# A change to a kernel

A Trainium2 kernel in Tile. Each change is traced through the code before it is run; then its result is given, and at the end why.

## The inputs

The reference program's inputs, by name, type and shape:

~~~text
L0_attn_x: float32 [2, 4096, 256]
L0_attn_sin: float32 [1024, 16]
L0_attn_cos: float32 [1024, 16]
L0_attn_decay: float32 [16, 2, 1]
L0_attn_Wq: float32 [256, 256]
L0_attn_Wv: float32 [256, 256]
L0_attn_Wo: float32 [256, 256]
L0_attn_Wg: float32 [256, 256]
L0_attn_ln_g: float32 [256]
L0_attn_ln_b: float32 [256]
L0_ffn_gate_W: float32 [256, 8]
L0_ffn_W1: float32 [8, 256, 512]
L0_ffn_b1: float32 [8, 512]
L0_ffn_W2: float32 [8, 512, 256]
L0_ffn_b2: float32 [8, 256]
~~~

## The kernel

This version passes the check below.

~~~python
from contextlib import ExitStack
import concourse.bass as bass
import concourse.tile as tile
from concourse import mybir
from concourse.bass import ds, ts
from concourse.masks import make_identity
from concourse._compat import with_exitstack
FP = mybir.dt.float32
I32 = mybir.dt.int32
AF = mybir.ActivationFunctionType
ALU = mybir.AluOpType
AX = mybir.AxisListType
P = 128
TB = 512
NT = TB // P
SL = 256
EPS = 1e-5
FEW = 5
LAG = 5
ENG = mybir.EngineType
IN_ORDER = {ENG.PE, ENG.DVE, ENG.Activation, ENG.SP}
SYNC = mybir.DependencyInfo(mybir.DependencyClass.Sync, mybir.DependencyReason.DATA)
GROUPS = (12, 4)
@with_exitstack
def kernel_body(
    ctx: ExitStack,
    tc: tile.TileContext,
    x: bass.AP,
    decay: bass.AP,
    wqT: bass.AP,
    wvT: bass.AP,
    wgT: bass.AP,
    woT: bass.AP,
    ln_g: bass.AP,
    ln_b: bass.AP,
    gate_w: bass.AP,
    w1: bass.AP,
    b1: bass.AP,
    w2: bass.AP,
    b2: bass.AP,
    out: bass.AP,
):
    nc = tc.nc
    B, L, D = x.shape
    H = decay.shape[0]
    E, _, F = w1.shape
    NC = D // P
    NF = F // P
    NB = B * L // TB
    BPS = L // TB
    DH = D // H
    assert sum(GROUPS) == NB
    xb = x.rearrange("b (n t p) d -> (b n) p t d", t=NT, p=P)
    ob = out.rearrange("b (n t p) d -> (b n) p t d", t=NT, p=P)
    const = ctx.enter_context(tc.tile_pool(name="const", bufs=1))
    ctx.enter_context(tc.manual_schedule(engines=IN_ORDER))
    work = ctx.enter_context(tc.tile_pool(name="work", bufs=2))
    small = ctx.enter_context(tc.tile_pool(name="small", bufs=2))
    slot = ctx.enter_context(tc.tile_pool(name="slot", bufs=2))
    ROW = D + 8
    KEPT = NC * F + D + NF + 1
    dram = ctx.enter_context(tc.tile_pool(name="dram", bufs=1, space=bass.MemoryType.DRAM))
    ps_a = ctx.enter_context(tc.tile_pool(name="ps_a", bufs=3, space=bass.MemoryType.PSUM))
    ps_y = ctx.enter_context(tc.tile_pool(name="ps_y", bufs=2, space=bass.MemoryType.PSUM))
    ps_s = ctx.enter_context(tc.tile_pool(name="ps_s", bufs=3, space=bass.MemoryType.PSUM))
    lam_col = const.tile([P, NC], FP, tag="lam_col", name="lam_col")
    x_tiles = {}
    WIDE = 5
    wide_done = []
    def wide_tile(name):
        wide_done.append(False)
        t = work.tile([P, NT, D], FP, tag="x", name=name, bufs=WIDE)
        return t, len(wide_done) - 1
    def wide_is_free():
        return wide_done[-WIDE]
    def load_x(i):
        t, k = wide_tile(f"x_{i}")
        nc.sync.dma_start(out=t, in_=xb[i])
        x_tiles[i] = t, k
    def load_square(name, w):
        t = const.tile([P, NC, D], FP, tag=name, name=name)
        nc.sync.dma_start(out=t, in_=w.rearrange("(c p) o -> p c o", p=P))
        return t
    load_x(0)
    lam_row = const.tile([1, H], FP, tag="lam_row", name="lam_row")
    nc.sync.dma_start(out=lam_row, in_=decay[:, 1, :].rearrange("h x -> x h"))
    wv_sb = load_square("wv_sb", wvT)
    wg_sb = load_square("wg_sb", wgT)
    wq_sb = load_square("wq_sb", wqT)
    lng_sb = const.tile([P, NC], FP, tag="lng", name="lng_sb")
    nc.sync.dma_start(out=lng_sb, in_=ln_g)
    lnb_sb = const.tile([P, NC], FP, tag="lnb", name="lnb_sb")
    nc.sync.dma_start(out=lnb_sb, in_=ln_b)
    wo_sb = load_square("wo_sb", woT)
    gw_sb = const.tile([P, NC, E], FP, tag="gw", name="gw_sb")
    nc.sync.dma_start(out=gw_sb, in_=gate_w.rearrange("(c p) e -> p c e", p=P))
    ident = const.tile([P, P], FP, tag="ident", name="ident")
    make_identity(nc, ident)
    ones = const.tile([P, P], FP, tag="ones", name="ones")
    nc.vector.memset(ones, 1.0)
    tri = const.tile([P, P], FP, tag="tri", name="tri")
    nc.gpsimd.memset(tri, 0.0)
    nc.gpsimd.affine_select(
        out=tri, in_=tri, compare_op=ALU.is_gt, fill=-1.0, base=0,
        pattern=[[1, P]], channel_multiplier=-1,
    )
    lam_ch = const.tile([1, H, DH], FP, tag="lam_ch", name="lam_ch")
    nc.vector.tensor_copy(lam_ch, lam_row.unsqueeze(2).broadcast_to([1, H, DH]))
    eps_sb = const.tile([P, 1], FP, tag="eps", name="eps_sb")
    nc.vector.memset(eps_sb, EPS)
    half_neg = const.tile([P, NT, 1], FP, tag="half_neg", name="half_neg")
    nc.vector.memset(half_neg, -0.5)
    rank_sb = const.tile([P, NT, E], FP, tag="rank", name="rank_sb")
    for e in range(E):
        nc.vector.memset(rank_sb[:, :, e : e + 1], float(E - e))
    within = const.tile([P, E, NT + 1], FP, tag="within", name="within")
    nc.vector.memset(within, 1.0)
    nc.vector.memset(within[:, :, 0:1], 0.0)
    takes = []
    for k in range(2):
        takes.append(const.tile([P, E, NT + 1], FP, tag=f"take_{k}", name=f"take_{k}"))
        nc.vector.memset(takes[k][:, :, NT:], 0.0)
    load_x(1)
    load_x(2)
    kept = const.tile([P, E, KEPT], FP, tag="kept", name="kept")
    w2_sb = const.tile([P, E, NF, D], FP, tag="w2_sb", name="w2_sb")
    for e in range(E):
        nc.vector.memset(kept[:, e, KEPT - 1 :], float(E - e))
    def keep(e, after):
        dma = nc.sync.dma_start(
            out=w2_sb[:, e, :, :], in_=w2[e].rearrange("(c p) d -> p c d", p=P)
        )
        if after is not None:
            tc.add_manual_dep(dma.ins, after, SYNC, reason="not all at once")
        at = 0
        for src, n in (
            (w1[e].rearrange("(c p) f -> p c f", p=P), NC),
            (b2[e : e + 1].partition_broadcast(P), 1),
            (b1[:, ts(e, NF)].unsqueeze(1), 1),
        ):
            size = n * src.shape[-1]
            nc.sync.dma_start(
                out=kept[:, e, at : at + size].rearrange("p (c f) -> p c f", c=n), in_=src
            )
            at += size
    MAXS = 21
    m_tab = const.tile([1, MAXS, E], FP, tag="m_tab", name="m_tab")
    nc.gpsimd.iota(m_tab, [[1, MAXS], [0, E]], base=0, channel_multiplier=0,
                   allow_small_or_imprecise_dtypes=True)
    row_tab = const.tile([1, 2, MAXS, E], FP, tag="row_tab", name="row_tab")
    nc.gpsimd.iota(row_tab[:, 1], [[0, MAXS], [1, E]], base=0, channel_multiplier=0,
                   allow_small_or_imprecise_dtypes=True)
    m_rows = const.tile([1, 4, E], FP, tag="m_rows", name="m_rows")
    nc.vector.tensor_scalar_mul(m_rows, m_tab[:, :4, :], float(SL))
    NONE = 2 * TB * max(GROUPS)
    zeros = const.tile([P, 1, D], FP, tag="zeros", name="zeros")
    nc.gpsimd.memset(zeros, 0.0)
    none = const.tile([P, 2 * E - 1, ROW - D], FP, tag="none", name="none")
    nc.gpsimd.iota(none, [[P, 2 * E - 1], [0, ROW - D]], base=NONE, channel_multiplier=1,
                   allow_small_or_imprecise_dtypes=True)
    nc.gpsimd.memset(none[:, :, 1:2], 0.0)
    def put_none(rows, k, n):
        rows = rows.rearrange("(n p) d -> p n d", p=P)
        return (
            nc.gpsimd.dma_start(out=rows[:, :, :D], in_=zeros.broadcast_to([P, n, D])),
            nc.gpsimd.dma_start(out=rows[:, :, D:], in_=none[:, k : k + n, :]),
        )
    no_rows = dram.tile([E * P, ROW], FP, tag="no_rows", name="no_rows")
    number = const.tile([P, NT, ROW - D], FP, tag="number", name="number")
    nc.gpsimd.iota(number, [[2 * P, NT], [0, ROW - D]], base=0, channel_multiplier=2,
                   allow_small_or_imprecise_dtypes=True)
    class Group:
        def __init__(self, k, n_blocks):
            self.k, self.n_blocks = k, n_blocks
            self.full = max(0, 4 * n_blocks - 7)
            self.rest = 8 * n_blocks + 7 - 2 * self.full
            assert self.rest <= MAXS
            self.cap = n_blocks * TB + P
            self.dump = E * self.cap
            rows = self.dump + (E - 1) * P
            self.xs = dram.tile([rows, ROW], FP, tag=f"xs_{k}", name=f"xs_{k}")
            self.ys = dram.tile(
                [NONE + (2 * E - 1) * P, D], FP, tag=f"ys_{k}", name=f"ys_{k}"
            )
            self.first = const.tile([P, E], FP, tag=f"first_{k}", name=f"first_{k}")
            nc.gpsimd.iota(self.first, [[self.cap, E]], base=0, channel_multiplier=0,
                           allow_small_or_imprecise_dtypes=True)
            self.base = self.first
            self.taken = const.tile([1, E], FP, tag=f"taken_{k}", name=f"taken_{k}")
            nc.vector.memset(self.taken, 0.0)
            self.filled = []
            self.stored = []
            self.dumps = const.tile([1, MAXS, 1], FP, tag=f"dumps_{k}", name=f"dumps_{k}")
            nc.vector.tensor_scalar(
                self.dumps, m_tab[:, :, 0:1], float(E - 1 - self.rest), 0.0, ALU.add, ALU.max
            )
            nc.vector.tensor_scalar(
                self.dumps, self.dumps, float(P), float(self.dump), ALU.mult, ALU.add
            )
            self.off = const.tile([1, MAXS, E], FP, tag=f"off_{k}", name=f"off_{k}")
            nc.vector.scalar_tensor_tensor(
                self.off, m_tab, float(P), self.dumps.broadcast_to([1, MAXS, E]),
                ALU.mult, ALU.subtract,
            )
        def put(self, dma, filled=None):
            key = f"xs_{self.k}"
            tc.declare_no_dep(dma.ins, group=key, reason="rows of their own")
            tc.add_to_no_dep_group(key, dma.ins)
            (self.filled if filled is None else filled).append(dma.ins.name)
        def put_none(self, row, e):
            self.put(nc.gpsimd.dma_start(out=self.xs[ds(row, P), :], in_=no_rows[ts(e, P), :]))
        def get(self, dma, writers):
            tc.add_to_no_dep_group(f"xs_{self.k}", dma.ins)
            for name in writers:
                tc.add_manual_dep(dma.ins, name, SYNC, reason="rows written before")
        def store(self, dma):
            key = f"ys_{self.k}"
            tc.declare_no_dep(dma.ins, group=key, reason="rows of their own")
            tc.add_to_no_dep_group(key, dma.ins)
            self.stored.append(dma.ins.name)
    groups = [Group(k, n) for k, n in enumerate(GROUPS)]
    def put_nones(after):
        for dma in put_none(no_rows, 0, E):
            tc.add_manual_dep(dma.ins, after, SYNC, reason="weights come first")
        for gr in groups:
            for dma in put_none(gr.xs[gr.dump :, :], E, E - 1):
                tc.add_manual_dep(dma.ins, after, SYNC, reason="weights come first")
                gr.put(dma)
    place = {}
    for gr in groups:
        for j in range(gr.n_blocks):
            place[len(place)] = (gr, j)
    def rstd_of(var, name, last=False):
        n = var.shape[1]
        r = small.tile([P, n, 1], FP, tag="rstd", name=f"rstd_{name}", bufs=6)
        if last:
            nc.scalar.activation(r, var, AF.Sqrt, bias=eps_sb)
            nc.vector.reciprocal(r, r)
            return r
        nc.vector.tensor_scalar_add(r, var, EPS)
        nc.gpsimd.tensor_tensor(r, r, half_neg[:, :n, :], ALU.pow)
        return r
    def row_stats(src, name):
        mv = small.tile([P, NT, 2], FP, tag="mv", name=f"mv_{name}")
        for t in range(NT):
            st = small.tile([P, 6], FP, tag="bnst", name=f"bnst_{name}_{t}", bufs=4)
            nc.vector.bn_stats(st, src(t))
            nc.vector.bn_aggr(mv[:, t, :], st)
        return mv
    def normalise(dst, src, mv, r, name):
        less = small.tile([P, 2, 1], FP, tag="less2", name=f"less_{name}")
        nc.vector.scalar_tensor_tensor(
            less, mv[:, 2:, 0:1], -1.0, r[:, 2:, :], ALU.mult, ALU.mult
        )
        for t in range(2):
            nc.vector.tensor_scalar(
                dst[:, t, :], src(t), mv[:, t, 0:1], r[:, t, :], ALU.subtract, ALU.mult
            )
        for t in range(2, NT):
            nc.scalar.activation(
                dst[:, t, :], src(t), AF.Identity, bias=less[:, t - 2, :], scale=r[:, t, :]
            )
    def columns_of(src, dst, name):
        for c in range(NC):
            pt = ps_a.tile([P, TB], FP, tag="pa", name=f"pt_{name}_{c}")
            for t in range(NT):
                nc.tensor.transpose(pt[:, ts(t, P)], src[:, t, ts(c, P)], ident)
            nc.scalar.copy(dst[:, c, :], pt)
    def project(w, xT, o, name):
        ps = ps_a.tile([P, TB], FP, tag="pa", name=name)
        for c in range(NC):
            last = nc.tensor.matmul(
                ps, w[:, c, ts(o, P)], xT[:, c, :], start=(c == 0), stop=(c == NC - 1)
            )
        projected[0] = last.ins.name
        return ps
    projected = [None]
    states = {}
    x1s = {}
    slots = []
    def attention(i):
        x_t, x_k = x_tiles.pop(i)
        xT = work.tile([P, NC, TB], FP, tag="xT", name=f"xT_{i}", bufs=1)
        columns_of(x_t, xT, f"x_{i}")
        yield
        state = work.tile([P, NC, TB], FP, tag="state", name=f"state_{i}")
        for o in range(NC):
            v_ps = project(wv_sb, xT, o, f"v_{i}_{o}")
            first = i % BPS == 0
            nc.vector.tensor_tensor_scan(
                state[:, o, :],
                lam_col[:, o : o + 1].broadcast_to([P, TB]),
                v_ps,
                0.0 if first else states[i - 1][:, o, TB - 1 : TB],
                ALU.mult,
                ALU.add,
            )
        states[i] = state
        yield
        gate = work.tile([P, NC, TB], FP, tag="gate", name=f"gate_{i}")
        for o in range(NC):
            g_ps = project(wg_sb, xT, o, f"g_{i}_{o}")
            nc.scalar.activation(gate[:, o, :], g_ps, AF.Tanh, scale=0.5)
            nc.vector.scalar_tensor_tensor(
                gate[:, o, :], gate[:, o, :], 1.0, g_ps, ALU.add, ALU.mult
            )
        yield
        y = work.tile([P, NC, TB], FP, tag="y", name=f"y_{i}", bufs=1)
        for o in range(NC):
            q_ps = project(wq_sb, xT, o, f"q_{i}_{o}")
            nc.vector.tensor_tensor(y[:, o, :], q_ps, state[:, o, :], ALU.mult)
        yield
        yn = work.tile([P, NT, D], FP, tag="y", name=f"yn_{i}", bufs=1)
        yt = []
        for t2 in range(NT // 2):
            pt = ps_y.tile([P, 2, D], FP, tag="py", name=f"yt_{i}_{t2}")
            for u in range(2):
                for c in range(NC):
                    nc.tensor.transpose(
                        pt[:, u, ts(c, P)], y[:, c, ts(2 * t2 + u, P)], ident
                    )
            yt.append(pt)
        mv = row_stats(lambda t: yt[t // 2][:, t % 2, :], f"y{i}")
        r = rstd_of(mv[:, :, 1:2], f"y{i}")
        yield
        normalise(yn, lambda t: yt[t // 2][:, t % 2, :], mv, r, f"y{i}")
        yield
        yg = work.tile([P, NC, TB], FP, tag="yg", name=f"yg_{i}", bufs=1)
        for c in range(NC):
            pt = ps_a.tile([P, TB], FP, tag="pa", name=f"yc_{i}_{c}")
            for t in range(NT):
                nc.tensor.transpose(pt[:, ts(t, P)], yn[:, t, ts(c, P)], ident)
            nc.scalar.activation(
                yg[:, c, :], pt, AF.Identity,
                bias=lnb_sb[:, c : c + 1], scale=lng_sb[:, c : c + 1],
            )
            nc.vector.tensor_tensor(yg[:, c, :], yg[:, c, :], gate[:, c, :], ALU.mult)
        yield
        rr = work.tile([P, NT, ROW], FP, tag="x1", name=f"x1_{i}", bufs=3)
        nc.vector.tensor_scalar_add(rr[:, :, D:], number, float(2 * TB * place[i][1]))
        for t2 in range(NT // 2):
            o_ps = ps_a.tile([P, 2, D], FP, tag="pa", name=f"ao_{i}_{t2}")
            for u in range(2):
                for c in range(NC):
                    nc.tensor.matmul(
                        o_ps[:, u, :], yg[:, c, ts(2 * t2 + u, P)], wo_sb[:, c, :],
                        start=(c == 0), stop=(c == NC - 1),
                    )
            nc.vector.tensor_tensor(
                rr[:, 2 * t2 : 2 * t2 + 2, :D], o_ps, x_t[:, 2 * t2 : 2 * t2 + 2, :], ALU.add
            )
        wide_done[x_k] = True
        x1 = rr
        mv = row_stats(lambda t: rr[:, t, :D], f"a{i}")
        r = rstd_of(mv[:, :, 1:2], f"a{i}")
        yield
        normalise(x1[:, :, :D], lambda t: rr[:, t, :D], mv, r, f"a{i}")
        x1s[i] = x1
        yield
        x1T = work.tile([P, NC, TB], FP, tag="x1T", name=f"x1T_{i}", bufs=1)
        columns_of(x1, x1T, f"x1_{i}")
        yield
        lg_ps = ps_y.tile([P, NT, E], FP, tag="py", name=f"lg_{i}")
        for t in range(NT):
            for c in range(NC):
                nc.tensor.matmul(
                    lg_ps[:, t, :], x1T[:, c, ts(t, P)], gw_sb[:, c, :],
                    start=(c == 0), stop=(c == NC - 1),
                )
        def stat(name):
            return small.tile([P, NT, 1], FP, tag=name, name=f"{name}_{i}")
        def row(name):
            return small.tile([P, NT, E], FP, tag=name, name=f"{name}_{i}")
        def wide(s):
            return s.broadcast_to([P, NT, E])
        m = stat("m")
        nc.vector.tensor_reduce(m, lg_ps, AX.X, ALU.max)
        less = small.tile([P, NT, E + 1], FP, tag="less_lg", name=f"less_lg_{i}")
        nc.vector.tensor_tensor(less[:, :, :E], lg_ps, wide(m), ALU.subtract)
        hot = small.tile([P, 2, NT, E], FP, tag="hot", name=f"hot_{i}")
        eq = row("eq")
        nc.vector.scalar_tensor_tensor(
            eq, less[:, :, :E], 0.0, rank_sb, ALU.is_equal, ALU.mult
        )
        first = x1[:, :, D + 1 : D + 2]
        nc.vector.tensor_reduce(first, eq, AX.X, ALU.max)
        nc.vector.tensor_tensor(hot[:, 0], eq, wide(first), ALU.is_equal)
        rest = row("rest")
        nc.vector.scalar_tensor_tensor(
            rest, hot[:, 0], -3.0e38, less[:, :, :E], ALU.mult, ALU.add
        )
        nc.vector.tensor_reduce(less[:, :, E:], rest, AX.X, ALU.max)
        g = small.tile([P, NT, E + 1], FP, tag="g", name=f"g_{i}")
        nc.scalar.activation(g, less, AF.Exp)
        eq2 = row("eq2")
        nc.vector.tensor_tensor(eq2, rest, wide(less[:, :, E:]), ALU.is_equal)
        nc.vector.tensor_tensor(eq2, eq2, rank_sb, ALU.mult)
        best = stat("best")
        nc.vector.tensor_reduce(best, eq2, AX.X, ALU.max)
        nc.vector.tensor_tensor(hot[:, 1], eq2, wide(best), ALU.is_equal)
        gr, j = place[i]
        taken = takes[i % 2]
        nc.vector.tensor_tensor(
            taken[:, :, :NT].rearrange("p e t -> p t e"), hot[:, 0], hot[:, 1], ALU.add
        )
        upto = small.tile([P, E * (NT + 1)], FP, tag="upto", name=f"upto_{i}")
        nc.vector.tensor_tensor_scan(
            upto, within.rearrange("p e t -> p (e t)"), taken.rearrange("p e t -> p (e t)"),
            0.0, ALU.mult, ALU.add,
        )
        den = stat("den")
        nc.vector.tensor_reduce(den, g[:, :, :E], AX.X, ALU.add)
        nc.vector.scalar_tensor_tensor(den, den, 1e-8, g[:, :, E:], ALU.mult, ALU.add)
        nc.vector.tensor_scalar_add(den, den, 1.0)
        nc.vector.reciprocal(den, den)
        second = x1[:, :, D + 3 : D + 4]
        nc.vector.tensor_tensor(second, g[:, :, E:], den, ALU.mult)
        nc.vector.tensor_tensor(x1[:, :, D + 2 : D + 3], den, second, ALU.subtract)
        yield
        n_ps = ps_y.tile([P, E, NT + 1], FP, tag="py", name=f"n_{i}")
        nc.tensor.matmul(n_ps, ones, upto, start=True, stop=False)
        nc.tensor.matmul(
            n_ps, tri, taken.rearrange("p e t -> p (e t)"), start=False, stop=True
        )
        at = row("at")
        nc.vector.tensor_tensor(
            at, n_ps[:, :, :NT].rearrange("p e t -> p t e"),
            gr.base.unsqueeze(1).broadcast_to([P, NT, E]), ALU.add,
        )
        base = small.tile([P, E], FP, tag=f"base", name=f"base_{i}")
        nc.vector.tensor_tensor(base, n_ps[:, :, NT], gr.base, ALU.add)
        gr.base = base
        nc.vector.tensor_tensor(
            hot, hot, at.unsqueeze(1).broadcast_to([P, 2, NT, E]), ALU.mult
        )
        pos = small.tile([P, 2, NT, 1], I32, tag="pos", name=f"pos_{i}", bufs=3)
        with nc.allow_low_precision(reason="row numbers are whole and below 2 ** 24"):
            nc.vector.tensor_reduce(
                pos.rearrange("p k t o -> p (k t) o"), hot.rearrange("p k t e -> p (k t) e"),
                AX.X, ALU.add,
            )
        filled = gr.filled
        def scatter(t):
            for k in range(2):
                dma = nc.gpsimd.indirect_dma_start(
                    out=gr.xs,
                    out_offset=bass.IndirectOffsetOnAxis(ap=pos[:, k, t, :], axis=0),
                    in_=x1s[i][:, t, :],
                    in_offset=None,
                )
                gr.put(dma, filled)
                if paced[0] is not None:
                    tc.add_manual_dep(dma.ins, paced[0], SYNC, reason="not all at once")
        to_scatter.extend((scatter, t, filled) for t in range(NT))
        schedule(gr, j)
        if i < FEW or j == gr.n_blocks - 1:
            scatter_all()
        yield
    to_scatter = []
    paced = [None]
    def scatter_some():
        if to_scatter:
            scatter, t, _ = to_scatter.pop(0)
            scatter(t)
    def scatter_all():
        paced[0] = None
        while to_scatter:
            scatter_some()
    def schedule(gr, j):
        n = max(0, 4 * (j + 1) - 7) - max(0, 4 * j - 7)
        plan_slots(gr, f"{gr.k}_{j}", n, False)
        if j == gr.n_blocks - 1:
            ends = small.tile([1, E], I32, tag="s_ends", name=f"ends_{gr.k}")
            nc.vector.tensor_copy(ends, gr.base[:1, :])
            for e in range(E):
                row = nc.values_load(
                    ends[:, e : e + 1], engines=[ENG.Pool],
                    min_val=e * gr.cap, max_val=(e + 1) * gr.cap - P,
                )
                gr.put_none(row, e)
            plan_slots(gr, f"{gr.k}_rest", gr.rest, True)
    def plan_slots(gr, name, n, rest):
        if n == 0:
            return
        size = P if rest else SL
        def vec(tag, dtype=FP):
            return small.tile([1, E], dtype, tag=f"s_{tag}", name=f"{tag}_{name}")
        def tab(tag):
            return small.tile([1, MAXS, E], FP, tag=f"s_{tag}", name=f"{tag}_{name}")[:, :n, :]
        def wide(v):
            return v.unsqueeze(1).broadcast_to([1, n, E])
        gone = vec("gone")
        nc.vector.scalar_tensor_tensor(
            gone, gr.taken, float(P), gr.first[:1, :], ALU.mult, ALU.add
        )
        rows = vec("rows", I32)
        nc.vector.scalar_tensor_tensor(
            rows, gr.base[:1, :], float(size - 1 if rest else 0), gone, ALU.add, ALU.subtract
        )
        full = vec("full", I32)
        nc.vector.tensor_single_scalar(
            full, rows, size.bit_length() - 1, ALU.logical_shift_right
        )
        upto = vec("upto")
        nc.vector.tensor_tensor_scan(upto, ones[:1, :E], full, 0.0, ALU.mult, ALU.add)
        below = vec("below")
        nc.vector.tensor_tensor(below, upto, full, ALU.subtract)
        got = tab("got")
        nc.vector.tensor_tensor(got, wide(below), m_tab[:, :n, :], ALU.is_le)
        past = tab("past")
        nc.vector.tensor_tensor(past, wide(upto), m_tab[:, :n, :], ALU.is_le)
        nc.vector.tensor_tensor(got, got, past, ALU.subtract)
        row = vec("row")
        nc.vector.scalar_tensor_tensor(row, below, -float(size), gone, ALU.mult, ALU.add)
        if not rest:
            took = vec("take")
            nc.vector.tensor_reduce(took, got.rearrange("x m e -> x e m"), AX.X, ALU.add)
            nc.vector.scalar_tensor_tensor(
                gr.taken, took, float(size // P), gr.taken, ALU.mult, ALU.add
            )
        off = gr.off if rest else m_rows
        nc.vector.tensor_tensor(row_tab[:, 0, :n, :], wide(row), off[:, :n, :], ALU.add)
        both = small.tile([1, 2, MAXS, E], FP, tag="s_both", name=f"both_{name}", bufs=1)[:, :, :n, :]
        nc.vector.tensor_tensor(
            both, row_tab[:, :, :n, :], got.unsqueeze(1).broadcast_to([1, 2, n, E]), ALU.mult
        )
        plan = small.tile([1, 2, MAXS, 1], I32, tag="s_plan", name=f"plan_{name}", bufs=5)
        with nc.allow_low_precision(reason="row and expert numbers"):
            nc.vector.tensor_reduce(plan[:, :, :n, :], both, AX.X, ALU.add)
        if rest:
            nc.vector.tensor_tensor(
                plan[:, 0, :n, :], plan[:, 0, :n, :], gr.dumps[:, :n, :], ALU.add
            )
        for m in range(n):
            slots.append((gr, f"{name}_{m}", plan, m, size, gr.filled))
        gr.filled = []
    def load_slot(s):
        gr, name, plan, m, size, writers = s
        row = nc.values_load(
            plan[0:1, 0, m, :], engines=[ENG.SP],
            min_val=0, max_val=gr.dump + (E - 1) * P - size,
        )
        xg = slot.tile([P, SL // P, ROW], FP, tag="xg", name=f"xg_{name}", bufs=4)
        xg = xg[:, : size // P, :]
        gr.get(
            nc.sync.dma_start(
                out=xg, in_=gr.xs[ds(row, size), :].rearrange("(p t) d -> p t d", p=P),
            ),
            writers,
        )
        return gr, name, plan, m, size, xg
    def slot_weights(s):
        gr, name, plan, m, size, xg = s
        e = nc.values_load(
            plan[0:1, 1, m, :], engines=[ENG.Activation], min_val=0, max_val=E - 1
        )
        w1_t = slot.tile([P, 1, NC * F], FP, tag="w1", name=f"w1_{name}", bufs=3)
        nc.scalar.copy(w1_t, kept[:, ds(e, 1), : NC * F])
        wb = slot.tile([P, 1, KEPT - NC * F], FP, tag="wb", name=f"wb_{name}", bufs=4)
        nc.scalar.copy(wb, kept[:, ds(e, 1), NC * F :])
        w1_t = w1_t[:, 0, :].rearrange("p (c f) -> p c f", c=NC)
        return gr, name, plan, m, size, xg, w1_t, wb[:, 0, :]
    def slot_columns(s):
        gr, name, plan, m, size, xg, w1_t, wb = s
        xgT = slot.tile([P, NC, SL], FP, tag="xgT", name=f"xgT_{name}")[:, :, :size]
        pt = ps_s.tile([P, NC, SL], FP, tag="ps", name=f"xt_{name}")[:, :, :size]
        for c in range(NC):
            for t in range(size // P):
                nc.tensor.transpose(pt[:, c, ts(t, P)], xg[:, t, ts(c, P)], ident)
        nc.scalar.copy(xgT, pt)
        return gr, name, plan, m, size, xg, xgT, w1_t, wb
    def slot_first(s):
        gr, name, plan, m, size, xg, xgT, w1_t, wb = s
        b1_t = wb[:, D : D + NF]
        hT = slot.tile([P, NF, SL], FP, tag="hT", name=f"hT_{name}")[:, :, :size]
        per = TB // size
        for f0 in range(0, NF, per):
            ph = ps_s.tile([P, per, size], FP, tag="ps", name=f"ph_{name}_{f0}")
            for u in range(per):
                for c in range(NC):
                    nc.tensor.matmul(
                        ph[:, u, :], w1_t[:, c, ts(f0 + u, P)], xgT[:, c, :],
                        start=(c == 0), stop=(c == NC - 1),
                    )
            for u in range(per):
                f = f0 + u
                nc.scalar.activation(
                    hT[:, f, :], ph[:, u, :], AF.Relu, bias=b1_t[:, f : f + 1]
                )
        return gr, name, plan, m, size, xg, hT, wb
    def slot_second(s):
        gr, name, plan, m, size, xg, hT, wb = s
        n_t = size // P
        b2_t = wb[:, :D].unsqueeze(1)
        e = nc.values_load(plan[0:1, 1, m, :], engines=[ENG.PE], min_val=0, max_val=E - 1)
        y = slot.tile([P, SL // P, D], FP, tag="ysl", name=f"ysl_{name}", bufs=4)[:, :n_t, :]
        po = ps_s.tile([P, SL // P, D], FP, tag="ps", name=f"po_{name}")[:, :n_t, :]
        for t in range(n_t):
            for f in range(NF):
                nc.tensor.matmul(
                    po[:, t, :], hT[:, f, ts(t, P)], w2_sb[:, ds(e, 1), f, :],
                    start=(f == 0), stop=(f == NF - 1),
                )
        weight = slot.tile([P, SL // P, 1], FP, tag="weight", name=f"weight_{name}")[:, :n_t, :]
        to = slot.tile([P, SL // P, 1], I32, tag="to", name=f"to_{name}", bufs=4)[:, :n_t, :]
        mine = wb[:, D + NF :]
        nc.vector.scalar_tensor_tensor(
            to, xg[:, :, D + 1 : D + 2], mine, xg[:, :, D : D + 1], ALU.is_equal, ALU.add
        )
        nc.vector.scalar_tensor_tensor(
            weight, xg[:, :, D + 1 : D + 2], mine, xg[:, :, D + 2 : D + 3],
            ALU.is_equal, ALU.mult,
        )
        nc.vector.tensor_tensor(weight, weight, xg[:, :, D + 3 : D + 4], ALU.add)
        nc.vector.tensor_tensor(y, po, b2_t.broadcast_to([P, n_t, D]), ALU.add)
        for t in range(n_t):
            last = nc.vector.scalar_tensor_tensor(
                y[:, t, :], y[:, t, :], weight[:, t, :], xg[:, t, :D], ALU.mult, ALU.add
            )
        paced[0] = last.ins.name
        return gr, size, to, y
    def store_slot(s):
        gr, size, to, y = s
        for t in range(size // P):
            gr.store(nc.gpsimd.indirect_dma_start(
                out=gr.ys,
                out_offset=bass.IndirectOffsetOnAxis(ap=to[:, t, :], axis=0),
                in_=y[:, t, :],
                in_offset=None,
            ))
        left[gr.k] -= size // P
        if left[gr.k] == 0:
            to_load.extend((i, h) for i in place if place[i][0] is gr for h in range(HT))
    HT = NT // 2
    def load_sum(i, h):
        gr, j = place[i]
        if wide_is_free():
            y2, k = wide_tile(f"y2_{i}_{h}")
            y2 = y2.rearrange("p (t k) d -> p t k d", k=2)
        else:
            y2, k = work.tile([P, NT, ROW], FP, tag="x1", name=f"y2_{i}_{h}", bufs=3), None
            y2 = y2.rearrange("p t d -> p (t d)")[:, : NT * D]
            y2 = y2.rearrange("p (t k d) -> p t k d", k=2, d=D)
        dma = nc.sync.dma_start(
            out=y2,
            in_=gr.ys[ts(2 * j + h, TB), :].rearrange("(t p k) d -> p t k d", t=HT, p=P),
        )
        for name in gr.stored:
            tc.add_manual_dep(dma.ins, name, SYNC, reason="rows stored before")
        to_weigh.extend((i, h, t, y2, k) for t in range(HT))
        came.extend([clock[0]] * HT)
    def weigh(i, h, t, y2, k):
        if t == 0:
            stats[i, h] = small.tile([P, HT, 2], FP, tag="mvf", name=f"mvf_{i}_{h}", bufs=WIDE + 1)
        z = y2[:, t, 0, :]
        nc.vector.tensor_tensor(z, z, y2[:, t, 1, :], ALU.add)
        st = small.tile([P, 6], FP, tag="bnst", name=f"bnst_f{i}_{h}_{t}", bufs=4)
        nc.vector.bn_stats(st, z)
        nc.vector.bn_aggr(stats[i, h][:, t, :], st)
        if t == HT - 1:
            to_scale.append((i, h, y2, k))
    def scale_of(i, h, y2, k):
        r = rstd_of(stats[i, h][:, :, 1:2], f"f{i}_{h}", not any(left.values()))
        to_less.append((i, h, y2, k, r))
    def less_of(i, h, y2, k, r):
        less = small.tile([P, HT, 1], FP, tag="less", name=f"less_{i}_{h}", bufs=3)
        nc.vector.scalar_tensor_tensor(
            less, stats[i, h][:, :, 0:1], -1.0, r, ALU.mult, ALU.mult
        )
        to_end.append((i, h, y2, k, r, less))
    def end(i, h, y2, k, r, less):
        for t in range(HT):
            z = y2[:, t, 0, :]
            nc.scalar.activation(z, z, AF.Identity, bias=less[:, t, :], scale=r[:, t, :])
        to_write.append((i, h, y2, k))
    def write_out():
        for k in written:
            wide_done[k] = True
        written.clear()
        for i, h, y2, k in to_write:
            nc.sync.dma_start(out=ob[i][:, ts(h, HT), :], in_=y2[:, :, 0, :])
            if k is not None:
                written.append(k)
        to_write.clear()
    loaded, ready, turned, hidden, out_of = [], [], [], [], []
    to_load, to_weigh, to_scale, to_less = [], [], [], []
    to_end, to_write, written = [], [], []
    stats = {}
    left = {gr.k: 2 * gr.full + gr.rest for gr in groups}
    turn = [0]
    clock = [0]
    came = []
    WAY = 4
    debt = [0.0]
    def load_ahead():
        while slots and len(loaded) + len(ready) + len(turned) < 3:
            if any(slots[0][5] is filled for _, _, filled in to_scatter):
                if loaded or ready or turned:
                    break
                scatter_all()
            loaded.append(load_slot(slots.pop(0)))
    def turn_ahead():
        if not turned:
            weights_ahead()
        if ready and not turned:
            turned.append(slot_columns(ready.pop(0)))
    def weights_ahead():
        if loaded and not ready:
            ready.append(slot_weights(loaded.pop(0)))
    def combining():
        return to_load or to_weigh or to_scale or to_less or to_end or to_write
    def some_combining(n):
        write_out()
        while to_end:
            end(*to_end.pop(0))
        parts = list(to_less)
        to_less.clear()
        for k in range(n):
            if to_load and len(to_weigh) <= 2 * HT and wide_is_free():
                load_sum(*to_load.pop(0))
            elif to_weigh and came[0] + WAY <= clock[0]:
                came.pop(0)
                weigh(*to_weigh.pop(0))
            else:
                debt[0] += n - k
                break
        for part in parts:
            less_of(*part)
        while to_scale:
            scale_of(*to_scale.pop(0))
    def half():
        turn[0] ^= 1
        done, size = 0, P
        if turn[0] or not hidden:
            load_ahead()
            turn_ahead()
            if turned:
                size = done = turned[0][4]
                weights_ahead()
                hidden.append(slot_first(turned.pop(0)))
        if not done and (len(hidden) == 2 or (hidden and not turned and not slots)):
            size = done = hidden[0][4]
            out_of.append(slot_second(hidden.pop(0)))
        elif out_of:
            store_slot(out_of.pop(0))
        if done and not turn[0] and to_scatter:
            far = sum(all(s[5] is not filled for _, _, filled in to_scatter) for s in slots)
            for _ in range(-(-len(to_scatter) // (far + 1))):
                scatter_some()
        load_ahead()
        turn_ahead()
        if not any(left.values()):
            return done
        todo = 3 * len(to_load) + len(to_weigh)
        debt[0] += todo * size / (P * max(1, 2 * sum(left.values()) - 8))
        clock[0] += size // P
        due = int(debt[0])
        debt[0] -= due
        some_combining(due)
        return done
    steps = {i: attention(i) for i in range(NB)}
    next(steps[0])
    lam_flat = lam_ch.rearrange("x h d -> x (h d)")
    lam_ps = ps_a.tile([P, TB], FP, tag="pa", name="lam_ps")
    for c in range(NC):
        nc.tensor.transpose(lam_ps[:, c : c + 1], lam_flat[:, ts(c, P)], ident[:1, :1])
    nc.vector.tensor_copy(lam_col, lam_ps[:, :NC])
    to_keep = list(range(E))
    for i in range(NB + 2):
        now = sum(s[4] for s in slots + loaded) + sum(s[4] for s in ready + turned)
        now = 2 * min(5 * SL, now - SL * min(LAG, max(0, i - FEW)))
        def fill(parts):
            nonlocal now
            if to_keep:
                keep(to_keep.pop(0), projected[0])
            load_ahead()
            done, part = 0, now / parts
            while now > 0 and done < part:
                size = half() or SL
                done += size
                now -= size
        older, old, new, after = (
            steps[j] if 0 <= j < NB else iter(()) for j in (i - 2, i - 1, i, i + 1)
        )
        next(old, None)
        next(new, None)
        next(older, None)
        next(old, None)
        if i > FEW:
            fill(8)
        next(new, None)
        next(older, None)
        if i > FEW:
            fill(7)
        next(old, None)
        fill(6)
        next(new, None)
        if i == 0:
            nc.vector.tensor_scalar_mul(lng_sb, lng_sb, 0.5)
            nc.vector.tensor_scalar_mul(lnb_sb, lnb_sb, 0.5)
        if i == 1:
            put_nones(projected[0])
        fill(5)
        next(old, None)
        if 0 < i < NB - 2:
            load_x(i + 2)
        next(after, None)
        next(older, None)
        fill(4)
        next(old, None)
        fill(3)
        fill(2)
        fill(1)
    while half() or out_of:
        pass
    spare = 3
    while combining():
        while to_load and (wide_is_free() or spare > 0):
            spare -= not wide_is_free()
            load_sum(*to_load.pop(0))
        parts = list(to_less)
        to_less.clear()
        for _ in range(min(HT, len(to_weigh))):
            weigh(*to_weigh.pop(0))
        while to_scale:
            scale_of(*to_scale.pop(0))
        for part in parts:
            less_of(*part)
        while to_end:
            end(*to_end.pop(0))
        write_out()
def kernel(**inputs):
    import numpy as _np
    import concourse.bacc as _bacc
    import concourse.tile as _tile
    from concourse import mybir as _mybir
    from concourse.bass_utils import run_bass_kernel_spmd as _run
    a = {name[3:]: _np.asarray(v) for name, v in inputs.items()}
    def columns(v):
        return v.reshape(-1, P).T
    laid = {
        "x": a["attn_x"],
        "decay": a["attn_decay"],
        "wqT": a["attn_Wq"].T,
        "wvT": a["attn_Wv"].T,
        "wgT": a["attn_Wg"].T,
        "woT": a["attn_Wo"].T,
        "ln_g": columns(a["attn_ln_g"]),
        "ln_b": columns(a["attn_ln_b"]),
        "gate_w": a["ffn_gate_W"],
        "w1": a["ffn_W1"],
        "b1": columns(a["ffn_b1"]),
        "w2": a["ffn_W2"],
        "b2": a["ffn_b2"],
    }
    nc = _bacc.Bacc("TRN2", target_bir_lowering=False, num_devices=1)
    arrays, args = {}, []
    for name, v in laid.items():
        v = _np.ascontiguousarray(v)
        arrays[f"in_{name}_dram"] = v
        args.append(nc.dram_tensor(f"in_{name}_dram", v.shape, _mybir.dt.from_np(v.dtype), kind="ExternalInput").ap())
    args.append(nc.dram_tensor("out_0_dram", laid["x"].shape, _mybir.dt.float32, kind="ExternalOutput").ap())
    with _tile.TileContext(nc) as tc:
        kernel_body(tc, *args)
    r = _run(nc, [arrays], core_ids=[0])
    return r.results[0]["out_0_dram"]
~~~

## The check

Each version is built for the chip and then run in the instruction-level simulator with its race detector on. The run must end, and the outputs must be finite and agree with the reference within bounds. A version can fail by a data race, a semaphore race, a deadlock, NaN or inf, wrong values, a read of memory that it has not written, or a refusal by the build. The simulator fills memory that was never written with NaN and refuses most reads of bytes that still belong to an earlier tile. Tile gives a tile its slot at its first write; tiles of one tag take their slots in the order in which the code first writes them, while other ready work may be reordered; a deadlock over slots is found when the kernel is built. The race detector takes semaphore waits and drains, with what follows from them, as order. Queue order serves between TensorE's matmuls and transposes, except in the row-tile case below; on another engine it does not order a compute instruction's write after an earlier compute instruction's read, whatever the distance. It also counts as data races, when nothing orders them, two engines on one PSUM bank and 32-partition quadrant, reads included; two matmuls from different row tiles of one tiling mode into one bank and quadrant; and two Pool instructions in which different Q7 cores both read or both write the same 16 partitions, the cores being counted from each operand's start partition. A wait on an engine's compute instruction covers its earlier compute instructions. Most reads of SBUF or PSUM bytes last written under another tensor's name are refused, padding included.

## Change 1, to the kernel above

~~~diff
--- before.py
+++ after.py
@@ -1,4 +1,4 @@
-from contextlib import ExitStack
+from contextlib import ExitStack, nullcontext
 import concourse.bass as bass
 import concourse.tile as tile
 from concourse import mybir
@@ -531,7 +531,7 @@
             nc.vector.tensor_tensor(
                 plan[:, 0, :n, :], plan[:, 0, :n, :], gr.dumps[:, :n, :], ALU.add
             )
-        for m in range(n):
+        for m in reversed(range(n)):
             slots.append((gr, f"{name}_{m}", plan, m, size, gr.filled))
         gr.filled = []
     def load_slot(s):
@@ -569,6 +569,15 @@
                 nc.tensor.transpose(pt[:, c, ts(t, P)], xg[:, t, ts(c, P)], ident)
         nc.scalar.copy(xgT, pt)
         return gr, name, plan, m, size, xg, xgT, w1_t, wb
+    def unless_none(s):
+        gr, name, plan, m, size = s[:5]
+        if size == SL or m < gr.rest - (E - 1):
+            return nullcontext()
+        row = nc.values_load(
+            plan[0:1, 0, m, :], engines=[ENG.PE],
+            min_val=0, max_val=gr.dump + (E - 1) * P - size,
+        )
+        return tc.If(row < gr.dump)
     def slot_first(s):
         gr, name, plan, m, size, xg, xgT, w1_t, wb = s
         b1_t = wb[:, D : D + NF]
@@ -576,12 +585,13 @@
         per = TB // size
         for f0 in range(0, NF, per):
             ph = ps_s.tile([P, per, size], FP, tag="ps", name=f"ph_{name}_{f0}")
-            for u in range(per):
-                for c in range(NC):
-                    nc.tensor.matmul(
-                        ph[:, u, :], w1_t[:, c, ts(f0 + u, P)], xgT[:, c, :],
-                        start=(c == 0), stop=(c == NC - 1),
-                    )
+            with unless_none(s):
+                for u in range(per):
+                    for c in range(NC):
+                        nc.tensor.matmul(
+                            ph[:, u, :], w1_t[:, c, ts(f0 + u, P)], xgT[:, c, :],
+                            start=(c == 0), stop=(c == NC - 1),
+                        )
             for u in range(per):
                 f = f0 + u
                 nc.scalar.activation(
@@ -595,12 +605,13 @@
         e = nc.values_load(plan[0:1, 1, m, :], engines=[ENG.PE], min_val=0, max_val=E - 1)
         y = slot.tile([P, SL // P, D], FP, tag="ysl", name=f"ysl_{name}", bufs=4)[:, :n_t, :]
         po = ps_s.tile([P, SL // P, D], FP, tag="ps", name=f"po_{name}")[:, :n_t, :]
-        for t in range(n_t):
-            for f in range(NF):
-                nc.tensor.matmul(
-                    po[:, t, :], hT[:, f, ts(t, P)], w2_sb[:, ds(e, 1), f, :],
-                    start=(f == 0), stop=(f == NF - 1),
-                )
+        with unless_none(s):
+            for t in range(n_t):
+                for f in range(NF):
+                    nc.tensor.matmul(
+                        po[:, t, :], hT[:, f, ts(t, P)], w2_sb[:, ds(e, 1), f, :],
+                        start=(f == 0), stop=(f == NF - 1),
+                    )
         weight = slot.tile([P, SL // P, 1], FP, tag="weight", name=f"weight_{name}")[:, :n_t, :]
         to = slot.tile([P, SL // P, 1], I32, tag="to", name=f"to_{name}", bufs=4)[:, :n_t, :]
         mine = wb[:, D + NF :]
~~~

### Trace

1. The hunks in order.
   - Import: adds `nullcontext`.
   - `plan_slots`: the same slots enter `slots` with m descending. The tag `s_plan` and the writers list `gr.filled` are unchanged.
   - `unless_none`: new. It loads `plan[0:1, 0, m, :]` into a PE register and returns `tc.If(row < gr.dump)` for some slots.
   - `slot_first`: the matmuls that write `ph` (pool `ps_s`, tag `ps`, 3 banks) go under that condition. The `activation` reads of `ph` stay outside.
   - `slot_second`: the matmuls that write `po` (same tag) go under the condition. The `tensor_tensor` read of `po` stays outside.

2. Names and tuple shapes. `slot_first` receives `(gr, name, plan, m, size, xg, xgT, w1_t, wb)` and `slot_second` receives `(gr, name, plan, m, size, xg, hT, wb)`. In both, `s[:5]` is what `unless_none` unpacks. The upper bound `gr.dump + (E - 1) * P - size` is the one `load_slot` already uses for the same value. For size 128 it is dump + (E-2)*128, the last possible dump row. These operands are sound.

3. Does descending m break a dependency on rows of `xs`? All slots of one plan carry the same `gr.filled` list object, and `get` adds a wait on every name in it. In a middle plan with n = 4 the order is 3, 2, 1, 0, and each slot reads its own 256 rows written by those scatters. For the last plan, `put_none` for the rows past each end is traced before `plan_slots` and also lands in `gr.filled`. `load_ahead` compares `slots[0][5]` with pending scatters by list identity, which is the same for every m. Plans still follow each other in order. The order inside a plan therefore has no effect on the rows, and this closes.

4. Does the longer use of `plan` break its five slots? The new PE reads occur in `slot_first` and `slot_second`, and the latter already loads `plan[0:1, 1, m, :]` on PE. The last reader in trace order is still in `slot_second`, so no lifetime grows past the old one. The rewrite of a plan slot waits for its readers under Tile.

5. Which slots are conditional? `size == SL` gives a null context, so only rest slots count.
   - Group 0 has 12 blocks: full = 4*12-7 = 41, rest = 96+7-82 = 21.
   - Group 1 has 4 blocks: full = 9, rest = 32+7-18 = 21.
   - The 7 in those formulas matches E - 1 for E = 8, so the condition holds for m from 14 to 20. With descending order, m = 20 is the first rest slot worked on.

6. Is the test on `row` right? `dumps[m]` is max(0, m + 7 - 21)*128 + dump, which gives dump at m = 14, dump+128 at m = 15 and dump+768 at m = 20. Where `got` is zero for all experts, `both` is 0 and the plan row becomes `dumps[m]`, so `row < gr.dump` is false. Where one expert has it, `off` subtracted the dumps and the later add restores them, leaving a real row below dump. The predicate separates the two cases exactly.

7. Do empty rest slots occur at run time? Group 0 has 12*512*2 = 12288 rows, or 96 full tiles of 128, over 8 experts. The 41 full slots take 82 tiles. The rest used is sum(ceil(count/128)) - 82, between 14 and 21. Reaching 21 needs the eight part-filled tiles to hold only 128 rows together, with none empty. Ordinary routing gives around 17 or 18. So m = 20 has `got` all zero on any ordinary input, and the branch around its matmuls is not taken. Group 1 has the same margin.

8. What does the skipped branch leave? For m = 20, size 128, per = 4:
   - `ph = ps_s.tile([P, per, size], FP, tag="ps", ...)` is a new tile of 2048 bytes per partition, one bank.
   - Its only writers are `nc.tensor.matmul(ph[:, u, :], ...)`, now inside the condition.
   - `nc.scalar.activation(hT[:, f, :], ph[:, u, :], AF.Relu, ...)` then runs unconditionally for u = 0..3.

   Could anything else write `ph` under its name? No memset, no else branch and no other engine does. The bank's last bytes came from an earlier `xt_`, `ph_` or `po_` tile of tag `ps`, since by block 11 the three slots have been cycled many times.

9. Is such a read harmless? On the chip the bank would return old finite sums. Results of an empty slot go to `to` rows at NONE and beyond in `ys`, which `load_sum` never reads, so output values would survive. The check, however, refuses most reads of bytes last written under another tile's name, an `activation`'s like this one included, and does so before any value is weighed. The reuse is not hidden by shape: even a previous `ph` of equal shape is a different tile with a different name.

10. Does `po` behave alike? `nc.vector.tensor_tensor(y, po, b2_t..., ALU.add)` reads `po[:, :1, :]` after skipped matmuls, so it has the same fault, later. `hT` itself is written by the activations in either case, so it is not a second source.

11. Could PSUM order fail earlier? ACT reads `ph` after the block, and Tile treats an `If` as a unit and generates its semaphores. The Trainium skill's page "PSUM — Partial Sum Buffer" states that two engines on one bank and quadrant collide. The matmuls and the reader remain dependent through `ph` in the traced code. `start=(c == 0)` clears the written-bits within whichever branch runs, so a taken branch accumulates as before.

12. Could the build refuse the condition? The register lives on PE and every instruction in the block is a matmul, so no other engine needs the value for the printed body. How `tc.If` behaves under `manual_schedule` is not printed, so this stays a residual risk only.

13. Weighing. Reordering, predicate, bounds and plan lifetimes close. The failure met first should be the Relu read of `ph` in group 0's rest slot m = 20, an empty slot whose matmuls are skipped while its PSUM slot still holds an earlier tile's bytes. It depends on routing only in the extreme case of step 7 and not on the schedule. The `po` read ranks after it, and a build refusal is the lesser possibility. The forecast is a refused read of another tile's data.

Verdict before the run: it reads memory that it has not written, or goes out of bounds (chance of passing: 7 in 100).

### Result

The version read memory that it had not written, or went out of bounds.

~~~text
RuntimeError: Attempt to read data for psum tensor ph_0_rest_20_0_7176 (id: 440) accessed memory that's potentially conflicting with
  - ph_0_11_0_2_7091 (line 587, id: 437)
~~~

## Trying a fix

Step 8 found this fault: `ph_0_rest_20_0` is the Relu's source in empty slot m = 20, its matmuls are skipped, and the bank still holds `ph_0_11_0_2`, written under another name. A repair must give `ph`, and `po` of step 10, a write of its own outside the condition.

~~~diff
--- before.py
+++ after.py
@@ -570,8 +570,12 @@
         nc.scalar.copy(xgT, pt)
         return gr, name, plan, m, size, xg, xgT, w1_t, wb
-    def unless_none(s):
+    def unless_none(s, ps):
         gr, name, plan, m, size = s[:5]
         if size == SL or m < gr.rest - (E - 1):
             return nullcontext()
+        for u in range(ps.shape[1]):
+            nc.tensor.matmul(
+                ps[:, u, :], ident, zeros[:, 0, : ps.shape[2]], start=True, stop=True
+            )
         row = nc.values_load(
             plan[0:1, 0, m, :], engines=[ENG.PE],
@@ -586,5 +590,5 @@
         for f0 in range(0, NF, per):
             ph = ps_s.tile([P, per, size], FP, tag="ps", name=f"ph_{name}_{f0}")
-            with unless_none(s):
+            with unless_none(s, ph[:, :, :]):
                 for u in range(per):
                     for c in range(NC):
@@ -606,5 +610,5 @@
         y = slot.tile([P, SL // P, D], FP, tag="ysl", name=f"ysl_{name}", bufs=4)[:, :n_t, :]
         po = ps_s.tile([P, SL // P, D], FP, tag="ps", name=f"po_{name}")[:, :n_t, :]
-        with unless_none(s):
+        with unless_none(s, po):
             for t in range(n_t):
                 for f in range(NF):
~~~

Each conditional PSUM tile now takes its slot and receives zeros from TensorE before the branch. A skipped branch leaves zeros, and a taken one overwrites them because its first matmul starts a new group. No engine, pool or byte is added. The remaining risk is order: the reader waits on the conditional block, and a skipped block must still signal only after the earlier zero matmuls are complete. Chance of passing: 72 in 100.

The patched version passed the check.

The run confirms that writing the PSUM tile ahead of the branch cures the fault, and the feared early signal did not show; the patched version was not run on a chip. A write outside the condition is not the only possible repair, as the try has it: by the rule, a write of the same bytes in an else branch would also serve. It gives up part of the saving: in the seven conditional slots of each group the zero matmuls run even when the branch is taken. The `po` hunk was not tested alone, so its need is not proven by a run.

## Why change 1 failed

The rule is the check's: most reads of bytes last written under another tensor's name are refused, this Relu activation's included. It decides the case because the reader stands outside the condition and the skipped path wrote nothing. Before the change, unconditional matmuls filled both tiles in every slot.

On a chip (not run) the stale sums are likely finite. By the code, an empty slot's rows go to `ys` at `NONE` and beyond, which `load_sum` never reads.

The trace in hindsight. The forecast was right. Step 8 decided it, with step 7 showing that m = 20 is normally empty.

Step 3 is false in saying that in a middle plan "each slot reads its own 256 rows written by those scatters". Rows left over from earlier blocks stand in earlier plans' lists, and earlier slots' loads carried the waits for them; plan order is kept, so its conclusion stands.

In step 7, "around 17 or 18" is a guess. The runs settle step 12's doubt: `tc.If` under `manual_schedule` builds. The patched version keeps the descending order and passes, which settles that too. Step 10's `po` fault is real by the code, and the patched version removes it.

To carry over. When a change puts the writes of a tile under a runtime condition while its reader stays outside, check that every byte that is read is also written when the branch is not taken, even where the result is thrown away.
